# Four-layer attention and MLP network on four batches with context keys

A Trainium2 kernel in raw Bass, and a series of changes to it. Each change is traced through the code, then its result is given.

Five engine programs run side by side and are ordered only by hand-placed semaphores. The printed first layer walks 64 steps, 8 token tiles by 8 head pairs: the tensor engine forms scores from `Q0` and `K0`, the vector engine takes their row minimum, the scalar engine exponentiates, gpsimd normalises, and the weights are turned and applied to `V0`. The sync engine loads the inputs and rearranges the key and query parts from `HL` through the DRAM buffers `spare_k` and `spare_q` into partitions 0 to 95 of `K0` and `Q0`. Row 96 of `K0` carries the mask and row 96 of `Q0` carries ones, so one matmul over 97 partitions adds the mask to the scores. Later layers reuse the arena for merged key and value weights, and each MLP works on split high and low operands.

## The inputs

The reference program's inputs, by name, type and shape:

~~~text
x: float32 [4, 256, 256]
ctx_2048: float32 [4, 64, 256]
mask_BxS2_ik0: int32 [4, 64]
mask_BxS2_bf1: bool [4, 64]
L0_xattn_q_w: float32 [256, 256]
L0_xattn_q_b: float32 [256]
L0_xattn_kv_w: float32 [256, 512]
L0_xattn_kv_b: float32 [512]
L0_xattn_out_w: float32 [256, 256]
L0_xattn_out_b: float32 [256]
L0_xattn_postnorm_w: float32 [256]
L0_xattn_mlp_w1: float32 [256, 1024]
L0_xattn_mlp_b1: float32 [1024]
L0_xattn_mlp_w2: float32 [1024, 256]
L0_xattn_mlp_b2: float32 [256]
L1_xattn_ln1_scale: float32 [256]
L1_xattn_ln1_offset: float32 [256]
L1_xattn_wq1: float32 [256, 2048]
L1_xattn_bq1: float32 [2048]
L1_xattn_wk1: float32 [256, 2048]
L1_xattn_bk1: float32 [2048]
L1_xattn_wv1: float32 [256, 2048]
L1_xattn_bv1: float32 [2048]
L1_xattn_wo1: float32 [2048, 256]
L1_xattn_bo1: float32 [256]
L1_xattn_bias_k1: float32 [1, 1, 16, 128]
L1_xattn_bias_v1: float32 [1, 1, 16, 128]
L1_xattn_ln2_scale: float32 [256]
L1_xattn_ln2_offset: float32 [256]
L1_xattn_wq2: float32 [256, 2048]
L1_xattn_bq2: float32 [2048]
L1_xattn_wk2: float32 [256, 2048]
L1_xattn_bk2: float32 [2048]
L1_xattn_wv2: float32 [256, 2048]
L1_xattn_bv2: float32 [2048]
L1_xattn_wo2: float32 [2048, 256]
L1_xattn_bo2: float32 [256]
L1_xattn_bias_k2: float32 [1, 1, 16, 128]
L1_xattn_bias_v2: float32 [1, 1, 16, 128]
L1_xattn_ln_mlp_scale: float32 [256]
L1_xattn_ln_mlp_offset: float32 [256]
L1_xattn_w_fc1: float32 [256, 1024]
L1_xattn_b_fc1: float32 [1024]
L1_xattn_w_fc2: float32 [1024, 256]
L1_xattn_b_fc2: float32 [256]
L2_xattn_ln1_w: float32 [256]
L2_xattn_ln1_b: float32 [256]
L2_xattn_q_w: float32 [256, 256]
L2_xattn_q_b: float32 [256]
L2_xattn_k_w: float32 [256, 256]
L2_xattn_k_b: float32 [256]
L2_xattn_v_w: float32 [256, 256]
L2_xattn_v_b: float32 [256]
L2_xattn_cproj_w: float32 [256, 256]
L2_xattn_cproj_b: float32 [256]
L2_xattn_ln2_w: float32 [256]
L2_xattn_ln2_b: float32 [256]
L2_xattn_fc_w: float32 [256, 1024]
L2_xattn_fc_b: float32 [1024]
L2_xattn_proj_w: float32 [1024, 256]
L2_xattn_proj_b: float32 [256]
L3_xattn_ln1_scale: float32 [256]
L3_xattn_ln1_offset: float32 [256]
L3_xattn_wq1: float32 [256, 2048]
L3_xattn_bq1: float32 [2048]
L3_xattn_wk1: float32 [256, 2048]
L3_xattn_bk1: float32 [2048]
L3_xattn_wv1: float32 [256, 2048]
L3_xattn_bv1: float32 [2048]
L3_xattn_wo1: float32 [2048, 256]
L3_xattn_bo1: float32 [256]
L3_xattn_bias_k1: float32 [1, 1, 16, 128]
L3_xattn_bias_v1: float32 [1, 1, 16, 128]
L3_xattn_ln2_scale: float32 [256]
L3_xattn_ln2_offset: float32 [256]
L3_xattn_wq2: float32 [256, 2048]
L3_xattn_bq2: float32 [2048]
L3_xattn_wk2: float32 [256, 2048]
L3_xattn_bk2: float32 [2048]
L3_xattn_wv2: float32 [256, 2048]
L3_xattn_bv2: float32 [2048]
L3_xattn_wo2: float32 [2048, 256]
L3_xattn_bo2: float32 [256]
L3_xattn_bias_k2: float32 [1, 1, 16, 128]
L3_xattn_bias_v2: float32 [1, 1, 16, 128]
L3_xattn_ln_mlp_scale: float32 [256]
L3_xattn_ln_mlp_offset: float32 [256]
L3_xattn_w_fc1: float32 [256, 1024]
L3_xattn_b_fc1: float32 [1024]
L3_xattn_w_fc2: float32 [1024, 256]
L3_xattn_b_fc2: float32 [256]
~~~

## The kernel

This version passes the check below. Parts that the changes do not touch are left out, as marked.

~~~python
import numpy as np
from contextlib import ExitStack
import concourse.bass as bass
from concourse import mybir
F32 = mybir.dt.float32
F32R = mybir.dt.float32r
I32 = mybir.dt.int32
U8 = mybir.dt.uint8
ACT = mybir.ActivationFunctionType
ALU = mybir.AluOpType
AX = mybir.AxisListType
P = 128
D = 256
DH = D // P
B = 4
S = 256
C = 64
TOK = B * S
TILES = TOK // P
H = 16
PAIRS = H // 2
HD = 16
HK = 128
F = 1024
FT = F // P
KEYS0 = S + C
VO = HD + 1
MASKED = -1.0e30
WIDTH = 4 * D + 1
RING = 4
WO = 3 * D + 1
VT0 = 5
ATTN = [("L1", 1), ("L1", 2), ("L3", 1), ("L3", 2)]
COLS = {}
def _col(name, n):
    COLS[name] = (sum(w for _, w in COLS.values()), n)
# ... lines 37 to 57 left out
NCOLS = sum(w for _, w in COLS.values())
ROWS = ["L0_out_b", "L0_mlp_b2", "L1_b_fc2", "L2_cproj_b", "L2_proj_b", "L3_b_fc2"]
UPDATES = [("L0", TILES), ("M0", B), ("T0", TILES), ("T1", TILES), ("M1", B),
           ("L2", TILES), ("M2", B), ("T2", TILES), ("T3", TILES), ("M3", B)]
def rows_before(phase):
    n = 0
    for name, k in UPDATES:
        if name == phase:
            return n
        n += k
    return n
def norms_before(phase):
    n = 0
    for name, k in UPDATES[1:]:
        if name == phase:
            return n
        n += k
    return n
def build(nc, t):
    ctx = ExitStack()
    with ctx:
        def sb(name, shape, dt=F32):
            return ctx.enter_context(nc.sbuf_tensor(name, shape, dt))
        def sem(name):
            return ctx.enter_context(nc.semaphore(name))
# ... lines 83 to 95 left out
        def overlay(name, shape, dt):
            with nc.sbuf_tensor(name, shape, dt) as tile:
                return tile
        arena_r = overlay("arena_r", [P, 16384], F32R)
        arena = sb("arena", [P, 16384])
        A = arena[:, 0:8192].rearrange("p (d g r s k) -> p d g r s k", d=DH, g=2, r=PAIRS, s=4)
        VW = arena[:, 8192:16384].rearrange("p (b r n) -> p b r n", b=B, r=PAIRS)
# ... lines 103 to 110 left out
        HL = sb("HL", [P, DH, 2, KEYS0 + S], F32R)
        first_r = overlay("first_r", [P, 2 * 4 * KEYS0], F32R)
        K0 = first_r[:, :].rearrange("p (m j n) -> p m j n", m=2, j=4)
        PN = H * C + H
        prob = sb("prob", [P, 2, PN])
        wq = sb("wq", [P, 2, 2, D], F32R)
        VT = sb("VT", [P, 2, B * C])
        u = sb("u", [P, 2, D])
        vpart = sb("vpart", [P, 2, D])
        KC = arena[:, 9728:13824].rearrange("p (m b n) -> p m b n", m=4, b=B)
        VC = arena[:, 13824:14912].rearrange("p (b r e c) -> p b r e c", b=B, r=PAIRS, e=2)
# ... lines 122 to 140 left out
        KT = split_a[:, 0:4 * B * C].rearrange("p (k c n) -> p k c n", k=2, c=2)
# ... lines 142 to 154 left out
        mx = sb("mx", [P, 2, H])
        mx2 = sb("mx2", [P, 2, H])
        sm = sb("sm", [P, 2, H])
        rinv = sb("rinv", [P, 2, H])
# ... lines 159 to 165 left out
        ps = ctx.enter_context(nc.psum_tensor("ps", [P, 8, 512], F32))
        spare_k = nc.dram_tensor("spare_k", (B, 2, 2, P, KEYS0), F32).ap()
        spare_q = nc.dram_tensor("spare_q", (B, 2, 2, P, S), F32).ap()
        in_vec = sem("in_vec")
        in_vw0 = sem("in_vw0")
        in_kin = sem("in_kin")
        in_w0 = sem("in_w0")
        in_base = sem("in_base")
        in_w1 = sem("in_w1")
# ... lines 175 to 178 left out
        stored = sem("stored")
        pool_set = sem("pool_set")
        consts_ready = sem("consts_ready")
        mask_ready = sem("mask_ready")
        kvd_ready = sem("kvd_ready")
        xb_ready = sem("xb_ready")
        proj_ps = sem("proj_ps")
        proj_act = sem("proj_act")
        proj_dve = sem("proj_dve")
        s0_ps = sem("s0_ps")
        nb_ready = sem("nb_ready")
        p0_ready = sem("p0_ready")
        hl_out = [sem(f"hl_out{i}") for i in range(2)]
        in_k0 = [sem(f"in_k0_{i}") for i in range(2)]
        in_q0 = [sem(f"in_q0_{i}") for i in range(2)]
        q0_set = sem("q0_set")
        row_set = sem("row_set")
        w0_scaled = sem("w0_scaled")
        base_ps = sem("base_ps")
        base_copied = sem("base_copied")
        hl_ready = sem("hl_ready")
        v0_ps = sem("v0_ps")
        v0_ready = sem("v0_ready")
        pv0_ps = sem("pv0_ps")
        o0_ready = sem("o0_ready")
        rinv0_ready = sem("rinv0_ready")
        w0_pool = sem("w0_pool")
        t0_ps = sem("t0_ps")
        pt0_ready = sem("pt0_ready")
# ... lines 208 to 261 left out
        def col(name, i=0, n=1):
            at = COLS[name][0] + i
            return cols[:, at:at + n]
        PASSES = ((0, 0), (0, 1), (1, 0))
        HALF = H // 2 * C
        def up_slot(l, b, f):
            if l == 2 and b == 0:
                bank, half = ((2, 4, 5, 6)[f // 2], f % 2)
            else:
                bank, half = f // 2, f % 2
            return ps[:, bank, half * 256:(half + 1) * 256]
        TURN_M = ((7, 7), (5, 5), (4, 2), (5, 5))
        def turn_bank(l, b):
            return TURN_M[l][b] if b < 2 else 4
        JOBS = [("kc", m) for m in range(4)] + [("vc", b) for b in range(B)]
        NJ = len(JOBS)
        def step0(n):
            quad, s = n // 4, n % 4
            return quad // 4, 2 * (quad % 4) + s % 2, s // 2
        def base0_out(t):
            bank = 7 - t if t < 4 else 7
            return ps[:, bank, 0:S] if t % 2 else ps[:, bank, 0:KEYS0]
        def v0_out(b, j):
            if j < 2:
                return ps[:, 7 if b else 3, 256 * j:256 * j + 256]
            return ps[:, 7 if b else 2, 0:P]
        block = ctx.enter_context(nc.Block())
        SEQ = (0, 1, 3, 4)
        @block.sync
        def _(sp):
            sp.dma_start(w0, t["w0"]).then_inc(in_base, 16)
            sp.dma_start(kinT[:, :, 0, :], t["kinT"][:, :, 0, :]).then_inc(in_base, 16)
            sp.dma_start(cols[:, :], t["cols"]).then_inc(in_vec, 16)
            sp.dma_start(mask_i[:, :], t["mask_i"]).then_inc(in_vec, 16)
            sp.dma_start(mask_u[:, :], t["mask_u"]).then_inc(in_vec, 16)
            sp.dma_start(bo[:, :, :], t["bo"]).then_inc(in_vec, 16)
            sp.dma_start(arena[:, 10752:11264].rearrange("p (d n) -> p d n", d=DH), t["vw0"]).then_inc(in_vw0, 16)
            def load_mlp(l):
                if l > 0:
                    sp.wait_ge(rows_done, rows_before(f"M{l - 1}") + B)
                sp.dma_start(w1[:, :, :], t["w1"][l]).then_inc(in_w1, 16)
                sp.dma_start(w2[:, :, :], t["w2"][l]).then_inc(in_w2, 16)
            def load_keys(a):
                if a >= 2:
                    sp.wait_ge(wq_ready, (a - 1) * H)
                sp.dma_start(lnb[:, a % 2, :, 0:D], t["lnb"][a]).then_inc(in_ln, 16)
                for h in range(H):
                    n = a * H + h
                    if n >= RING:
                        sp.wait_ge(vw_ps, n - RING + 1)
                        sp.wait_ge(vpart_ready, n - RING + 1)
                    sp.dma_start(ring[:, n % RING, :], t["heads"][a, h]).then_inc(in_ring[n % RING], 16)
            def spread0(b, m):
                q = 2 * b + m
                for w, (spare, at) in enumerate(((spare_k, slice(0, KEYS0)), (spare_q, slice(KEYS0, KEYS0 + S)))):
                    sp.wait_ge(hl_ready, 2 * q + w + 1)
                    sp.dma_start(spare[b, m].rearrange("c p n -> p c n"), HL[:, m, :, at].bitcast(F32))\
                        .then_inc(hl_out[w], 16)
                if b >= 1:
                    sp.wait_ge(s0_ps, 16 * (b - 1) + 8 * m + 8)
                if q == 0:
                    sp.wait_ge(mask_ready, 1)
                    sp.wait_ge(row_set, 32)
                sp.dma_start(K0[96:97, m, :, 0:C].bitcast(F32),
                             mask0[96:97, b * C:(b + 1) * C].bitcast(F32).unsqueeze(1).broadcast_to([1, 4, C]))\
                    .then_inc(in_k0[m], 16)
                sp.wait_ge(hl_out[0], 16 * (q + 1))
                for block, part in enumerate((0, 1, 0)):
                    sp.dma_start(K0[32 * block:32 * block + 32, m, :, :].bitcast(F32),
                                 spare_k[b, m, part].rearrange("(j q) n -> q j n", j=4)).then_inc(in_k0[m], 16)
                sp.wait_ge(hl_out[1], 16 * (q + 1))
                for block, part in enumerate((0, 0, 1)):
                    for e in range(2):
                        at = 32 * block + 16 * e
                        sp.dma_start(Q0[at:at + 16, m, :, e, :].bitcast(F32),
                                     spare_q[b, m, part].rearrange("(j e q) n -> e q j n", j=4, e=2)[e])\
                            .then_inc(in_q0[m], 16)
            sp.wait_ge(q0_set, 1)
            sp.dma_start(K0[96:97, :, :, :].bitcast(F32).rearrange("p m j n -> p (m j n)"),
                         first_q[0:1, 0:2 * 4 * KEYS0].bitcast(F32)).then_inc(row_set, 16)
            sp.wait_ge(pool_set, 1)
            sp.dma_start(first_q[96:97, :].bitcast(F32).rearrange("p (k n) -> p k n", n=P),
                         ones[96:97, :].unsqueeze(1).broadcast_to([1, 32, P])).then_inc(row_set, 16)
            spread0(0, 0)
            sp.dma_start(kinT[:, :, 1:B, :], t["kinT"][:, :, 1:B, :]).then_inc(in_kin, 16)
            spread0(0, 1)
            sp.dma_start(ctxT[:, :, :, :], t["ctxT"]).then_inc(in_w0, 16)
            sp.dma_start(ow0, t["ow0"]).then_inc(in_w0, 16)
            sp.dma_start(x[:, :, :], t["x"]).then_inc(in_w0, 16)
            sp.dma_start(brow[:, :, :], t["brow"]).then_inc(in_w0, 16)
            load_mlp(0)
            for b in range(1, B):
                spread0(b, 0)
                spread0(b, 1)
            sp.wait_ge(s0_ps, TILES * PAIRS)
            load_keys(0)
            load_mlp(1)
            load_keys(1)
            sp.wait_ge(vw_ps, 2 * H)
            sp.wait_ge(vpart_ready, 2 * H)
            sp.dma_start(wp2, t["wp2"]).then_inc(in_l2, 16)
            sp.dma_start(vw2, t["vw2"]).then_inc(in_l2, 16)
            sp.wait_ge(rows_done, rows_before("M1"))
            sp.dma_start(ctxD, t["ctxD"]).then_inc(in_l2, 16)
            load_mlp(2)
            sp.wait_ge(rows_done, rows_before("M2"))
            load_keys(2)
            load_mlp(3)
            load_keys(3)
            for b in range(B):
                sp.wait_ge(rows_done, rows_before("M3") + b + 1)
                sp.dma_start(t["out"][b], x[:, 2 * b:2 * b + 2, :]).then_inc(stored, 16)
            sp.wait_ge(stored, 16 * B)
        @block.gpsimd
        def _(pool):
            g = nc.gpsimd
            g.memset(ones[:, :], 1.0).then_inc(pool_set, 1)
            g.memset(V0, 0.0).then_inc(pool_set, 1)
            g.memset(ident[:, :], 0.0).then_inc(pool_set, 1)
            g.memset(e16q[:, :], 0.0).then_inc(pool_set, 1)
            pool.wait_ge(pool_set, 4)
            g.affine_select(out=ident[:, :], in_=ident[:, :], compare_op=ALU.not_equal, fill=1.0,
                            base=0, pattern=[[-1, P]], channel_multiplier=1).then_inc(pool_set, 1)
            g.memset(e16q[:, :].rearrange("p (q r) -> p q r", q=4)[:, :, HD:HD + 1], 1.0).then_inc(pool_set, 1)
            g.memset(lnb[:, :, 1, D:D + 1], 1.0).then_inc(pool_set, 1)
            pool.wait_ge(pool_set, 7)
            g.memset(neg_half[:, :], -0.5).then_inc(consts_ready, 1)
            pool.wait_ge(consts_ready, 1)
            def add_row(dst, n, name):
                g.tensor_tensor(dst[:, n, :], x[:, n, :], brow[:, ROWS.index(name), :], ALU.add).then_inc(xb_ready, 1)
            pool.wait_ge(in_vec, 64)
            def keys(a, heads):
                scale, shift = lnb[:, a % 2, 0, 0:D], lnb[:, a % 2, 1, 0:D]
                for h in heads:
                    n = a * H + h
                    k = n % 2
                    if h == 0:
                        pool.wait_ge(in_ln, 16 * (a + 1))
                        g.tensor_tensor(shift, shift, scale, ALU.subtract).then_inc(g_ready, 1)
                    pool.wait_ge(in_ring[n % RING], 16 * (n // RING + 1))
                    if n >= 2:
                        pool.wait_ge(wq_ready, n - 1)
                    g.tensor_tensor(u[:, k, :], ring[:, n % RING, 512:768], scale, ALU.mult).then_inc(u_ready, 1)
                    pool.wait_ge(vpart_ready, n + 1)
                    if h == 0:
                        if a > 0:
                            pool.wait_ge(crow_ps, a)
                        g.tensor_copy(vacc[:, :], vpart[:, k, :]).then_inc(vacc_ready, 1)
                    else:
                        pool.wait_ge(vacc_ready, n)
                        g.tensor_tensor(vacc[:, :], vacc[:, :], vpart[:, k, :], ALU.add).then_inc(vacc_ready, 1)
            def split_weights(l, j):
                c, high = j // 2, j % 2 == 0
                part = slice(c % 2 * 512, c % 2 * 512 + 512)
                two = slice(2 * (c - 4), 2 * (c - 4) + 2)
                w = w1[:, c // 2, part] if c < 4 else w2[:, two, :]
                wH = w1H[:, c // 2, part] if c < 4 else w2H[:, two, :]
                wL = w1L[:, c // 2, part] if c < 4 else w2L[:, two, :]
                if j == 0:
                    pool.wait_ge(in_w1, 16 * (l + 1))
                if j == 8:
                    pool.wait_ge(in_w2, 16 * (l + 1))
                if high:
                    g.tensor_copy(wH, w).then_inc(w_step, 1)
                else:
                    pool.wait_ge(w_step, 8 * l + c + 1)
                    g.tensor_tensor(wL, w, wH.bitcast(F32), ALU.subtract).then_inc(w_split, 1)
            def power(phase, i, width):
                n, k = norms_before(phase) + i, i % 2
                pool.wait_ge(var_ready, n + 1)
                g.tensor_tensor(rstd[:, k, 0:width], var[:, k, 0:width], neg_half[:, 0:width], ALU.pow)\
                    .then_inc(rstd_ready, 1)
            for n in range(TILES * PAIRS):
                pool.wait_ge(rinv0_ready, n + 1)
                w = prob0[:, n % 4, :].rearrange("p (e c) -> p e c", e=2)
                g.tensor_tensor(w, w, rinv[:, n % 2, 0:2].unsqueeze(2).broadcast_to([P, 2, KEYS0]), ALU.mult)\
                    .then_inc(w0_pool, 1)
                if n == 4:
                    pool.wait_ge(in_w0, 16 * 4)
                if 4 <= n < TILES + 4:
                    add_row(x0, n - 4, "L0_out_b")
                if 24 <= n < 56 and n % 2 == 0:
                    split_weights(0, (n - 24) // 2)
                if n in (53, 55):
                    power("M0", (n - 53) // 2, 2)
            def first_norms(a):
                power(f"T{a}", 0, 1)
                power(f"T{a}", 1, 1)
            def tokens(a):
                for n in range(TILES):
                    k = n % 2
                    if n + 2 < TILES:
                        power(f"T{a}", n + 2, 1)
                    if n == 0:
                        pool.wait_ge(crow_ready, a + 1)
                    pool.wait_ge(z_ready, SEQ[a] * TILES + n + 1)
                    g.tensor_tensor(x[:, n, :], x[:, n, :], crow[:, :], ALU.add).then_inc(xb_ready, 1)
                    pool.wait_ge(rinv_ready, 8 * a + n + 1)
                    pm = prob[:, k, 0:HALF].rearrange("p (h c) -> p h c", c=C)
                    g.tensor_tensor(pm, pm, rinv[:, k, 0:H // 2].unsqueeze(2).broadcast_to([P, H // 2, C]), ALU.mult)\
                        .then_inc(p_ready, 1)
                    if a % 2 == 1:
# ... lines 464 to 467 left out
            def mlp_rows(l, name):
                for b in range(B):
                    if b + 2 < B:
                        power(f"M{l}", b + 2, 2)
                    for n in (2 * b, 2 * b + 1):
                        if l > 0:
                            pool.wait_ge(zm_ready, l * B + b + 1)
                        add_row(x, n, name)
                    for pair in range(FT // 2):
                        two = slice(2 * pair, 2 * pair + 2)
                        pool.wait_ge(hid_ready, (l * B + b) * FT + 2 * pair + 2)
                        g.tensor_tensor(hidL[:, (b + 1) % 2, two, :], hid[:, (b + 1) % 2, two, :], hidH[:, b % 2, two, :].bitcast(F32),
                                        ALU.subtract).then_inc(hidL_ready, 1)
                    if l == 1 and b == 1:
                        pool.wait_ge(rows_done, rows_before("M1"))
                        g.memset(arena[:, 9728:14912], 0.0).then_inc(kc_step, 1)
                        pool.wait_ge(kc_step, 1)
                        g.memset(VC[0:C, :, :, 0, HD:VO], 1.0).then_inc(kc_clear, 1)
                        pool.wait_ge(kc_clear, 1)
                        g.memset(VC[C:P, :, :, 1, HD:VO], 1.0).then_inc(kc_clear, 1)
                        pool.wait_ge(kc_clear, 2)
            pool.wait_ge(xb_ready, TILES)
            mlp_rows(0, "L0_mlp_b2")
            keys(0, range(2))
# ... lines 492 to 501 left out
            for n in range(TILES):
                if n + 2 < TILES:
                    power("L2", n + 2, 1)
                pool.wait_ge(z_ready, 2 * TILES + n + 1)
                add_row(x, n, "L2_cproj_b")
                if n >= 4:
                    for j in range(4 * n - 16, 4 * n - 12):
# ... lines 509 to 522 left out
        def _(pe):
            mm = nc.tensor.matmul
            def project():
                for n, (kind, i) in enumerate(JOBS):
# ... lines 527 to 529 left out
                    if kind == "kc":
                        for d in range(DH):
                            mm(o[:, 0:B * C], wp2[:, d, 512 + i * P:512 + (i + 1) * P], ctxT[:, 0, d, :],
                               start=(d == 0), stop=False)
                        mm(o[:, 0:B * C], e16q[:, :], mask2[:, :], start=False, stop=True).then_inc(proj_ps, 1)
                    else:
                        for d in range(DH):
                            m = mm(o[:, 0:D], ctxD[:, d, i, :], vw2[:, 0, d, :], start=(d == 0), stop=(d == 1))
                        m.then_inc(proj_ps, 1)
            def turn_m(l, b):
# ... lines 540 to 543 left out
                for d in range(DH):
                    for u in range(2):
                        at = d * 256 + u * P
                        last = nc.tensor.transpose(ps[:, turn_bank(l, b), at:at + P],
                                                   z[:, k, u, d * P:(d + 1) * P], ident[:, :])
                last.then_inc(zmT_ps, 1)
            def up(l, b, fs):
# ... lines 551 to 583 left out
            def attend0():
                N = TILES * PAIRS
                def base(t):
# ... lines 587 to 589 left out
                    for d in range(DH):
                        last = mm(base0_out(t), w0[:, w, d, m * P:(m + 1) * P], kinT[:, d, b, C * w:KEYS0],
                                  start=(d == 0), stop=(d == 1))
                    last.then_inc(base_ps, 1)
                def values_of(b, j):
                    o = v0_out(b, j)
                    if j < 2:
                        for v in range(2):
                            for d in range(DH):
                                at = C * j + v * P
                                last = mm(o[:, v * P:(v + 1) * P], kinT[:, d, b, at:at + P], vw0[:, d, :, j, :],
                                          start=(d == 0), stop=(d == 1))
                    else:
                        for d in range(DH):
                            mm(o[0:C, 0:P], kinT[:, d, b, S:KEYS0], vw0[:, d, :, 0, :], start=(d == 0), stop=(d == 1))
                            last = mm(o[C:P, 0:P], kinT[:, d, b, 0:C], vw0[:, d, :, 1, :], start=(d == 0), stop=(d == 1))
                    last.then_inc(v0_ps, 1)
                def scores(n):
                    b, r, u = step0(n)
                    m, j = r // 4, r % 4
                    if n == 0:
                        pe.wait_ge(row_set, 32)
                    if n % 8 == 0:
                        pe.wait_ge(in_k0[m], 64 * (b + 1))
                        pe.wait_ge(in_q0[m], 96 * (b + 1))
                    if n == 1:
                        pe.wait_ge(v0_ready, 3)
                    if n >= 2:
                        pe.wait_ge(p0_ready, n - 1)
                    for e in range(2):
                        last = mm(ps[:, 2 * (n % 2) + e, 0:KEYS0], Q0[0:97, m, j, e, u * P:(u + 1) * P],
                                  K0[0:97, m, j, :], start=True, stop=True)
                    last.then_inc(s0_ps, 1)
                def turn(n):
# ... lines 624 to 628 left out
                    for c in range(VT0):
                        last = nc.tensor.transpose(ps[:, 4 + c // 4, (c % 4) * P:(c % 4 + 1) * P],
                                                   prob0[:, n % 4, c * P:(c + 1) * P], ident[:, :])
                    last.then_inc(t0_ps, 1)
                def values(n):
# ... lines 634 to 645 left out
                def output(g):
                    if g == 0:
                        pe.wait_ge(in_w0, 16 * 4)
                    pe.wait_ge(o0_ready, 2 * (g // 2 + 1))
                    bank = 6 if g == TILES - 2 else 7
                    for d in range(DH):
                        last = mm(ps[:, bank, 256:512], oT0[:, g // 2 % 2, g % 2, d, :], ow0[:, d, :],
                                  start=(d == 0), stop=(d == 1))
                    last.then_inc(o_ps, 1)
                def aside(step, b):
                    more = b + 1 < B
                    t = 4 * (b + 1)
                    if step == 0 and more:
                        pe.wait_ge(in_kin, 16)
                        pe.wait_ge(v0_ready, 3 * b + 3)
                        base(t)
# ... lines 662 to 690 left out
                for j in range(3):
                    values_of(0, j)
                pe.wait_ge(consts_ready, 1)
                for i in range(N + 4):
                    if i < N:
# ... lines 696 to 765 left out
            def tokens(a, seq):
                base = seq * TILES
                pe.wait_ge(a_act, H * (a + 1))
                def constant_row():
                    pe.wait_ge(vacc_ready, H * (a + 1))
                    pe.wait_ge(vw_act, H * (a + 1))
                    pe.wait_ge(vw_dve, H * (a + 1))
                    mm(ps[:, 6, 0:D], ones[:, :], vacc[:, :], start=True, stop=False)
                    mm(ps[:, 6, 0:D], ones[0:1, :], bo[:, a, :], start=False, stop=True).then_inc(crow_ps, 1)
                def scores(g):
                    n, k, b = base + g, g % 2, g // 2
                    pe.wait_ge(h_ready, n + 1)
                    if g >= 1:
                        pe.wait_ge(s_used, n)
                    sl = slice(2 * (b % 2), 2 * (b % 2) + 2)
                    for half in range(2):
                        cols_of = slice(4 * half, 4 * half + 4)
                        for d in range(DH):
                            last = mm(ps[:, half, :], hT[:, k, d, 0:P],
                                      A[:, d, b // 2, cols_of, sl, :].rearrange("p r s k -> p r (s k)"),
                                      start=(d == 0), stop=(d == 1))
                        last.then_inc(s_half if half == 0 else s_ps, 1)
# ... lines 788 to 850 left out
                def scores(g):
                    k, b = g % 2, g // 2
                    pe.wait_ge(q_ready, g + 1)
                    for m in range(4):
                        last = mm(ps[:, m, 0:4 * C], qT2[:, k, m, :], KC[:, m, b, :], start=True, stop=True)
                    last.then_inc(s_ps, 1)
# ... lines 857 to 872 left out
                def output(g):
                    pe.wait_ge(oT_ready, g + 1)
                    for d in range(DH):
                        last = mm(ps[:, 3, 256:512], oT[:, g % 2, d, :], vw2[:, 1, d, :], start=(d == 0), stop=(d == 1))
                    last.then_inc(o_ps, 1)
# ... lines 878 to 963 left out
                                cols[at, c:c + 1])
                return last
            ov = o[:, 0:D].rearrange("p (r e c) -> p r e c", r=PAIRS, e=2)
            copy(VC[0:C, i, :, 0, 0:HD], ov[0:C, :, 0, :], None)
            return copy(VC[C:P, i, :, 1, 0:HD], ov[C:P, :, 1, :], None)
        @block.scalar
        def _(act):
            a_ = nc.scalar.activation
            def copy(out, in_, bias):
                if bias is None:
                    return a_(out, in_, ACT.Copy)
                return a_(out, in_, ACT.Identity, bias=bias)
            act.wait_ge(pool_set, 1)
            a_(mx2[:, 0, 0:1], ones[:, 0:1], ACT.Exp)
            act.wait_ge(in_vec, 64)
            def base0(t):
                m, w = t // 2 % 2, t % 2
                b, at = t // 4, slice(KEYS0, KEYS0 + S) if w else slice(0, KEYS0)
                act.wait_ge(base_ps, t + 1)
                if b >= 1:
                    act.wait_ge(hl_out[w], 16 * (2 * (b - 1) + m + 1))
                if t == 1:
                    act.wait_ge(w0_scaled, 2)
                a_(HL[:, m, 0, at], base0_out(t), ACT.Identity,
                   bias=qb0[:, m:m + 1] if w else col("L0_k_b", m)).then_inc(base_copied, 1)
            def values_of0(b, j):
                act.wait_ge(v0_ps, 3 * b + max(j, 1) + 1)
                o = v0_out(b, j)
                if j < 2:
                    last = a_(V0[:, b, 3 * j:3 * j + 2, :, HD * j:HD * j + HD],
                              o.rearrange("p (t r c) -> p t r c", t=2, r=PAIRS), ACT.Copy)
                else:
                    a_(V0[0:C, b, 2, :, 0:HD], o[0:C, 0:P].rearrange("p (r c) -> p r c", r=PAIRS), ACT.Copy)
                    last = a_(V0[C:P, b, 2, :, HD:2 * HD], o[C:P, 0:P].rearrange("p (r c) -> p r c", r=PAIRS), ACT.Copy)
                last.then_inc(v0_ready, 1)
            def exp0(n):
# ... lines 1000 to 1004 left out
                for e in range(2):
                    last = a_(prob0[:, n % 4, e * KEYS0:(e + 1) * KEYS0], ps[:, 2 * (n % 2) + e, 0:KEYS0], ACT.Exp,
                              bias=nb[:, n % 2, e:e + 1], scale=-1.0, accum_out=sm[:, n % 2, e:e + 1])
                last.then_inc(p0_ready, 1)
            def values0(half):
                b, d = half // 2, half % 2
                act.wait_ge(pv0_ps, 4 * (half + 1))
                if b >= 2 and d == 0:
                    act.wait_ge(o_ps, 2 * (b - 1))
                a_(oT0[:, b % 2, :, d, :], ps[:, 6, 0:2 * P].rearrange("p (u n) -> p u n", u=2), ACT.Identity,
                   bias=col("L0_v_b", d)).then_inc(o0_ready, 1)
            def turned_o(n, bias, at):
                k = n % 2
                act.wait_ge(oT_ps, n + 1)
                for d in range(DH):
                    last = a_(oT[:, k, d, :], ps[:, 7, at + d * P:at + (d + 1) * P], ACT.Identity, bias=col(bias, d))
                last.then_inc(oT_ready, 1)
            MLP = (("L0_postnorm_w", "zero", "L0_mlp_b1", ACT.Gelu_apprx_tanh),
# ... lines 1023 to 1025 left out
            def turned_m(l, b):
# ... lines 1027 to 1029 left out
                for dst in (hT, hH):
                    for d in range(DH):
                        last = a_(dst[:, k, d, :], ps[:, turn_bank(l, b), d * 256:(d + 1) * 256], ACT.Identity,
                                  scale=col(scale, d), bias=col(offset, d))
                last.then_inc(hm_ready, 1)
            def gelus(l, b, fs):
                n = l * B + b
                _, _, bias, gelu = MLP[l]
                for f in fs:
                    if f % 2 == 0:
                        act.wait_ge(f1_ps, n * FT + f + 2)
                    a_(hidH[:, b % 2, f, :], up_slot(l, b, f), gelu, bias=col(bias, f))
                    a_(hid[:, (b + 1) % 2, f, :], up_slot(l, b, f), gelu, bias=col(bias, f)).then_inc(hid_ready, 1)
                    if f == FT // 2 - 1 and 1 <= b < B - 1:
                        turned_m(l, b + 1)
            N = TILES * PAIRS
            for t in range(4):
                base0(t)
            act.wait_ge(consts_ready, 1)
            for j in range(3):
                values_of0(0, j)
            for i in range(N + 4):
                step, b = i % 16, i // 16
                if i < N:
                    exp0(i)
                if b + 1 < B:
                    if step in (0, 2, 8, 10):
                        base0(4 * (b + 1) + (0, 2, 8, 10).index(step))
                    elif step == 12:
                        values_of0(b + 1, 0)
                        values_of0(b + 1, 1)
# ... lines 1061 to 1071 left out
            def plus_one(n, bank=7):
                act.wait_ge(zT_ps, n + 1)
                a_(hT[:, n % 2, :, 0:P], ps[:, bank, 0:D].rearrange("p (d n) -> p d n", d=DH), ACT.Identity,
                   bias=ones[:, 0:1]).then_inc(h_ready, 1)
            def scaled(n, scale, offset, bank=7):
                k = n % 2
                act.wait_ge(zT_ps, n + 1)
                for d in range(DH):
                    last = a_(hT[:, k, d, 0:P], ps[:, bank, d * P:(d + 1) * P], ACT.Identity,
                              scale=col(scale, d), bias=col(offset, d))
                last.then_inc(h_ready, 1)
            def mlp(l):
                for b in range(1, B):
                    if b >= 2:
                        act.wait_ge(f2_ps, l * B + b - 1)
                    gelus(l, b, range(FT))
            def keys(a, seq):
# ... lines 1089 to 1091 left out
                for step in range(H + 1):
                    n = a * H + step
                    k = n % 2
                    if step < H:
                        act.wait_ge(kv_ps, n + 1)
                        if n >= 2:
                            act.wait_ge(a_ps, n - 1)
                        a_(KT[:, k, 0, :], ps[:, k, 0:B * C], ACT.Identity, bias=kvd[:, 0, n:n + 1]).then_inc(k_ready, 1)
                        if n >= 2:
                            act.wait_ge(vw_ps, n - 1)
                        a_(VT[:, k, :], ps[:, k, 256:512], ACT.Identity, bias=kvd[:, 1, n:n + 1]).then_inc(v_ready, 1)
                        if n >= 2:
                            act.wait_ge(vacc_ready, n - 1)
                        a_(vpart[:, k, :], ring[:, n % RING, WO:WO + D], ACT.Copy, scale=col(f"{l}_bias_v{i}", step))\
                            .then_inc(vpart_ready, 1)
                    if step >= 1:
# ... lines 1108 to 1110 left out
                        slots = slice(0, 4, 3) if h % 2 == 0 else slice(1, 3)
                        a_(A[:, :, :, h // 2, slots, :].rearrange("p d g s k -> p (d g) s k"),
                           ps[:, 2 + k, :].rearrange("p (dg s k) -> p dg s k", dg=4, s=2), ACT.Copy).then_inc(a_act, 1)
                        act.wait_ge(vw_ps, n + 1)
# ... lines 1115 to 1118 left out
            def tokens(a, seq):
                base = seq * TILES
                scale = float(HK) ** -0.5
                def turned_p(g):
                    n, k = base + g, g % 2
                    act.wait_ge(pT_ps, n + 1)
                    for half in range(2):
                        last = a_(pT[:, k, 4 * half:4 * half + 4, :],
                                  ps[:, 3 + half, :].rearrange("p (c n) -> p c n", c=4), ACT.Copy)
                    last.then_inc(pT_act, 1)
                for g in range(TILES):
                    n, k = base + g, g % 2
                    act.wait_ge(sub_half, 8 * a + g + 1)
                    a_(prob[:, k, 0:HALF], prob[:, k, 0:HALF], ACT.Exp, scale=scale).then_inc(e_half, 1)
                    if g >= 1:
                        turned_p(g - 1)
                    act.wait_ge(s_used, n + 1)
                    a_(prob[:, k, H * C:PN], mx2[:, k, :], ACT.Exp, scale=-scale)
                    a_(prob[:, k, HALF:H * C], prob[:, k, HALF:H * C], ACT.Exp, scale=scale).then_inc(e_ready, 1)
                    if g + 1 < TILES:
                        plus_one(base + g + 1)
# ... lines 1140 to 1195 left out
        def _(dve):
            v = nc.vector
            steps = [0]
            def link(ins):
                steps[0] += 1
                ins.then_inc(dve_step, 1)
                dve.wait_ge(dve_step, steps[0])
            def copy(out, in_, bias):
                if bias is None:
                    return v.tensor_copy(out, in_)
                return v.tensor_scalar(out, in_, bias, None, ALU.add)
            v.memset(Q0[0:96, :, :, :, :].bitcast(F32), 0.0).then_inc(q0_set, 1)
            dve.wait_ge(in_base, 32)
            v.tensor_scalar(w0[:, 1, :, :], w0[:, 1, :, :], -1.0 / HD, None, ALU.mult).then_inc(w0_scaled, 1)
# ... lines 1210 to 1218 left out
            def split0(t):
                m, w = t // 2 % 2, t % 2
                at = slice(KEYS0, KEYS0 + S) if w else slice(0, KEYS0)
                dve.wait_ge(base_copied, t + 1)
                v.scalar_tensor_tensor(HL[:, m, 1, at], base0_out(t),
                                       qb0[:, m:m + 1] if w else col("L0_k_b", m), HL[:, m, 0, at].bitcast(F32),
                                       ALU.add, ALU.subtract).then_inc(hl_ready, 1)
            for t in range(4):
                split0(t)
            def max0(n):
                dve.wait_ge(s0_ps, n + 1)
                if n >= 2:
                    dve.wait_ge(p0_ready, n - 1)
                j = 2 * (n % 2)
                v.tensor_reduce(nb[:, n % 2, :], ps[:, j:j + 2, 0:KEYS0], AX.X, ALU.min).then_inc(nb_ready, 1)
            def copy0(n):
                dve.wait_ge(t0_ps, n + 1)
                if n >= 4:
                    dve.wait_ge(pv0_ps, (n - 4) // 2 + 1)
                v.tensor_copy(pT0[:, n % 4, :, :].rearrange("p c n -> p (c n)"),
                              ps[:, 4:6, :].rearrange("p q n -> p (q n)")[:, 0:VT0 * P]).then_inc(pt0_ready, 1)
            def invert0(n):
                k = n % 2
                dve.wait_ge(p0_ready, n + 1)
                if n >= 2:
                    dve.wait_ge(w0_pool, n - 1)
                v.reciprocal(rinv[:, k, 0:2], sm[:, k, 0:2]).then_inc(rinv0_ready, 1)
            def rows0(g):
                dve.wait_ge(o_ps, g + 1)
                dve.wait_ge(xb_ready, g + 1)
                bank = 6 if g == TILES - 2 else 7
                v.tensor_tensor(x0[:, g, :], ps[:, bank, 256:512], x0[:, g, :], ALU.add).then_inc(rows_done, 1)
            def spread(src, k, u, rms):
                if rms:
                    link(v.tensor_tensor_reduce(sq[:, 0:D], src, src, 1.0 / D, 0.0, ALU.mult, ALU.add, mv[:, k, u, 1:2]))
                else:
                    link(v.bn_stats(stat[:, k, u, :], src))
                    link(v.bn_aggr(mv[:, k, u, :], stat[:, k, u, :]))
                return v.tensor_scalar(var[:, k, u:u + 1], mv[:, k, u, 1:2], 1e-6 if rms else 1e-5, None, ALU.add)
            def normalise(dst, src, k, u, rms):
                if rms:
                    return v.tensor_scalar(dst, src, rstd[:, k, u:u + 1], None, ALU.mult)
                return v.tensor_scalar(dst, src, mv[:, k, u, 0:1], rstd[:, k, u:u + 1], ALU.subtract, ALU.mult)
            def mlp_spread(l, b):
                src, rms = (x0, True) if l == 0 else (x, False)
                for u in range(2):
                    last = spread(src[:, 2 * b + u, :], b % 2, u, rms)
                last.then_inc(var_ready, 1)
# ... lines 1267 to 1277 left out
            def mlp_split(l, b):
                dve.wait_ge(hm_ready, l * B + b + 1)
                v.tensor_tensor(hL[:, b % 2, :, :], hT[:, b % 2, :, :], hH[:, b % 2, :, :].bitcast(F32), ALU.subtract)\
                    .then_inc(hs_ready, 1)
            N = TILES * PAIRS
# ... lines 1283 to 1319 left out
            def keys_rest(a, h):
                n = a * H + h
                dve.wait_ge(v_ready, n + 1)
                v.scalar_tensor_tensor(KT[:, n % 2, 1, :], ps[:, n % 2, 0:B * C], kvd[:, 0, n:n + 1],
                                       KT[:, n % 2, 0, :].bitcast(F32), ALU.add, ALU.subtract).then_inc(k_rest, 1)
            def mlp(l):
                base = l * B
                def add(b):
                    dve.wait_ge(f2_ps, base + b + 1)
                    dve.wait_ge(xb_ready, TILES * XB_AT[f"M{l}"] + 2 * b + 2)
                    v.tensor_tensor(x[:, 2 * b:2 * b + 2, :], ps[:, 5:7, 0:D], x[:, 2 * b:2 * b + 2, :], ALU.add)\
                        .then_inc(rows_done, 1)
# ... lines 1332 to 1350 left out
            def first_z2():
                tile_spread(0)
                tile_spread(1)
                for g in range(2):
                    tile_z("L2", 2 * TILES + g, g)
                    tile_spread(g + 2)
# ... lines 1357 to 1370 left out
            def tile_spread(g):
                spread(x[:, g, :], g % 2, 0, False).then_inc(var_ready, 1)
            def tile_z(phase, n, g):
                k = g % 2
                if n >= 2:
                    dve.wait_ge(zT_ps, n - 1)
                dve.wait_ge(rstd_ready, norms_before(phase) + g + 1)
                normalise(z[:, k, 0, :], x[:, g, :], k, 0, False).then_inc(z_ready, 1)
# ... lines 1379 to 1386 left out
                    def of(stats, half):
                        return stats[:, k, part[half]].unsqueeze(2).broadcast_to([P, H // 2, C])
# ... lines 1389 to 1410 left out
                def add(g):
                    dve.wait_ge(o_ps, TILES + base + g + 1)
                    dve.wait_ge(xb_ready, TILES * XB_AT[f"T{a}"] + g + 1)
                    v.tensor_tensor(x[:, g, :], ps[:, 6, 0:D], x[:, g, :], ALU.add).then_inc(rows_done, 1)
# ... lines 1415 to 1439 left out
            def attend2(seq):
# ... lines 1441 to 1446 left out
                def queries(g):
                    dve.wait_ge(q_ps, g + 1)
                    v.tensor_tensor(qT2[:, g % 2, :, :], ps[:, 4, :].rearrange("p (m n) -> p m n", m=4),
                                    col("L2_q_b", 0, 4).unsqueeze(2).broadcast_to([P, 4, P]), ALU.add)\
                        .then_inc(q_ready, 1)
                def values(g):
# ... lines 1453 to 1457 left out
                    v.tensor_tensor(on[:, k, :].rearrange("p (q h c) -> p q h c", q=2, h=PAIRS), o[:, :, :, 0:HD],
                                    rk.unsqueeze(3).broadcast_to([P, 2, PAIRS, HD]), ALU.mult).then_inc(on_ready, 1)
                tile_z("L2", base + 2, 2)
                queries(0)
# ... lines 1462 to 1496 left out
            XB_AT = {"M0": 1, "T0": 2, "T1": 3, "M1": 4, "L2": 5, "M2": 6, "T2": 7, "T3": 8, "M3": 9}
# ... lines 1498 to 1512 left out
def _halves(w):
    return np.ascontiguousarray(np.asarray(w).reshape(-1, P, w.shape[-1]).transpose(1, 0, 2))
def _padded(w):
    out = np.zeros((w.shape[0], H, 32), w.dtype)
    out[:, :, :HD] = w.reshape(w.shape[0], H, HD)
    return out.reshape(w.shape[0], H * 32)
def _padded_bias(v, row16):
    out = np.zeros((H, 32), v.dtype)
    out[:, :HD] = v.reshape(H, HD)
    out[:, HD] = row16
    return out.reshape(4, P).T
# ... lines 1524 to 1577 left out
def kernel(**inputs):
# ... lines 1579 to 1582 left out
    for name, a in _layout(inputs).items():
        a = np.ascontiguousarray(a)
        arrays[f"in_{name}_dram"] = a
        t[name] = nc.dram_tensor(f"in_{name}_dram", a.shape, mybir.dt.from_np(a.dtype), kind="ExternalInput").ap()
# ... lines 1587 to 1589 left out
    out = nc.dram_tensor("out_0_dram", (B, S, D), F32, kind="ExternalOutput").ap()
# ... lines 1591 to 1595 left out
~~~

## The check

Each version is built for the chip and then run in the instruction-level simulator with its race detector on. The run must end, and the outputs must be finite and agree with the reference within bounds. A version can fail by a data race (a PSUM bank conflict among them), a semaphore race, a deadlock, NaN or inf, wrong values, a read of memory that it has not written, or a refusal by the build. The simulator fills memory that was never written with NaN and refuses most reads of bytes that still belong to an earlier tile.

## Change 1, to the kernel above

~~~diff
--- before.py
+++ after.py
@@ -321,7 +321,7 @@
                     sp.wait_ge(s0_ps, 16 * (b - 1) + 8 * m + 8)
                 if q == 0:
                     sp.wait_ge(mask_ready, 1)
-                    sp.wait_ge(row_set, 32)
+                    sp.wait_ge(row_set, 16)
                 sp.dma_start(K0[96:97, m, :, 0:C].bitcast(F32),
                              mask0[96:97, b * C:(b + 1) * C].bitcast(F32).unsqueeze(1).broadcast_to([1, 4, C]))\
                     .then_inc(in_k0[m], 16)
~~~

The change lowers the wait on `row_set` in `spread0` from 32 to 16, ahead of the first copy of `mask0` into row 96 of `K0`. Two things are to be checked: whether `row_set` at 16 implies that the whole fill of `K0[96:97]` has landed before that copy writes there, and whether the ones in `first_q[96:97]` have landed before `scores` reads `Q0`.

`row_set` is raised by two sync copies. The first fills `K0[96:97, :, :, :]` from `first_q[0:1, 0:2 * 4 * KEYS0]`, 2 x 4 x 320 = 2560 zeros. The second fills `first_q[96:97, :]` with 32 x 128 = 4096 ones. Each ends in `.then_inc(row_set, 16)`, and only `sp.wait_ge(pool_set, 1)` stands between them, so both can be in flight and the total is 32.

The Trainium skill, "DMA: Bandwidth & Descriptors", states that a copy's increments come from engines that finish independently, and that two copies in flight on one semaphore can fill each other's count. A value of 16 can therefore come from either copy. The copy of `mask0` into `K0[96:97, m, :, 0:C]` can then start while zeros for that row are still to land, and a late zero overwrites the mask.

In `scores`, `pe.wait_ge(row_set, 32)` still needs every increment of both copies, so the ones are in place for `Q0`. The wait in `spread0` has two possible satisfiers, which is a semaphore race.

Verdict: it fails with a semaphore race.

Result: the version failed with a semaphore race.

~~~text
SemaphoreRace: SP (I-69) waits for semaphore $132 row_set >= 16, which can be met by SP (I-60) (incremented it to 16) and also by SP (I-62) (incremented it to 32): on hardware the wait may pass after either.
~~~

## Change 2, to the kernel above

~~~diff
--- before.py
+++ after.py
@@ -192,7 +192,6 @@
         in_k0 = [sem(f"in_k0_{i}") for i in range(2)]
         in_q0 = [sem(f"in_q0_{i}") for i in range(2)]
         q0_set = sem("q0_set")
-        row_set = sem("row_set")
         w0_scaled = sem("w0_scaled")
         base_ps = sem("base_ps")
         base_copied = sem("base_copied")
@@ -296,6 +295,11 @@
             sp.dma_start(mask_u[:, :], t["mask_u"]).then_inc(in_vec, 16)
             sp.dma_start(bo[:, :, :], t["bo"]).then_inc(in_vec, 16)
             sp.dma_start(arena[:, 10752:11264].rearrange("p (d n) -> p d n", d=DH), t["vw0"]).then_inc(in_vw0, 16)
+            sp.dma_start(kinT[:, :, 1:B, :], t["kinT"][:, :, 1:B, :]).then_inc(in_kin, 16)
+            sp.dma_start(ctxT[:, :, :, :], t["ctxT"]).then_inc(in_w0, 16)
+            sp.dma_start(ow0, t["ow0"]).then_inc(in_w0, 16)
+            sp.dma_start(x[:, :, :], t["x"]).then_inc(in_w0, 16)
+            sp.dma_start(brow[:, :, :], t["brow"]).then_inc(in_w0, 16)
             def load_mlp(l):
                 if l > 0:
                     sp.wait_ge(rows_done, rows_before(f"M{l - 1}") + B)
@@ -321,7 +325,7 @@
                     sp.wait_ge(s0_ps, 16 * (b - 1) + 8 * m + 8)
                 if q == 0:
                     sp.wait_ge(mask_ready, 1)
-                    sp.wait_ge(row_set, 32)
+                    sp.wait_ge(consts_ready, 1)
                 sp.dma_start(K0[96:97, m, :, 0:C].bitcast(F32),
                              mask0[96:97, b * C:(b + 1) * C].bitcast(F32).unsqueeze(1).broadcast_to([1, 4, C]))\
                     .then_inc(in_k0[m], 16)
@@ -330,18 +334,14 @@
                     sp.dma_start(K0[32 * block:32 * block + 32, m, :, :].bitcast(F32),
                                  spare_k[b, m, part].rearrange("(j q) n -> q j n", j=4)).then_inc(in_k0[m], 16)
                 sp.wait_ge(hl_out[1], 16 * (q + 1))
+                if q == 0:
+                    sp.wait_ge(q0_set, 1)
                 for block, part in enumerate((0, 0, 1)):
                     for e in range(2):
                         at = 32 * block + 16 * e
                         sp.dma_start(Q0[at:at + 16, m, :, e, :].bitcast(F32),
                                      spare_q[b, m, part].rearrange("(j e q) n -> e q j n", j=4, e=2)[e])\
                             .then_inc(in_q0[m], 16)
-            sp.wait_ge(q0_set, 1)
-            sp.dma_start(K0[96:97, :, :, :].bitcast(F32).rearrange("p m j n -> p (m j n)"),
-                         first_q[0:1, 0:2 * 4 * KEYS0].bitcast(F32)).then_inc(row_set, 16)
-            sp.wait_ge(pool_set, 1)
-            sp.dma_start(first_q[96:97, :].bitcast(F32).rearrange("p (k n) -> p k n", n=P),
-                         ones[96:97, :].unsqueeze(1).broadcast_to([1, 32, P])).then_inc(row_set, 16)
             spread0(0, 0)
             sp.dma_start(kinT[:, :, 1:B, :], t["kinT"][:, :, 1:B, :]).then_inc(in_kin, 16)
             spread0(0, 1)
@@ -380,11 +380,14 @@
             g.memset(ident[:, :], 0.0).then_inc(pool_set, 1)
             g.memset(e16q[:, :], 0.0).then_inc(pool_set, 1)
             pool.wait_ge(pool_set, 4)
+            g.memset(K0[96:97, :, :, :].bitcast(F32), 0.0).then_inc(pool_set, 1)
+            g.memset(Q0[96:97, :, :, :, :].bitcast(F32), 1.0).then_inc(pool_set, 1)
+            pool.wait_ge(pool_set, 6)
             g.affine_select(out=ident[:, :], in_=ident[:, :], compare_op=ALU.not_equal, fill=1.0,
                             base=0, pattern=[[-1, P]], channel_multiplier=1).then_inc(pool_set, 1)
             g.memset(e16q[:, :].rearrange("p (q r) -> p q r", q=4)[:, :, HD:HD + 1], 1.0).then_inc(pool_set, 1)
             g.memset(lnb[:, :, 1, D:D + 1], 1.0).then_inc(pool_set, 1)
-            pool.wait_ge(pool_set, 7)
+            pool.wait_ge(pool_set, 9)
             g.memset(neg_half[:, :], -0.5).then_inc(consts_ready, 1)
             pool.wait_ge(consts_ready, 1)
             def add_row(dst, n, name):
@@ -607,8 +610,6 @@
                 def scores(n):
                     b, r, u = step0(n)
                     m, j = r // 4, r % 4
-                    if n == 0:
-                        pe.wait_ge(row_set, 32)
                     if n % 8 == 0:
                         pe.wait_ge(in_k0[m], 64 * (b + 1))
                         pe.wait_ge(in_q0[m], 96 * (b + 1))
~~~

The change fills row 96 of `K0` and `Q0` with gpsimd memsets instead of DMAs, drops `row_set`, and adds loads of `kinT`, `ctxT`, `ow0`, `x` and `brow` after `vw0`. Two things are to be checked: whether `consts_ready` orders both memsets before the `mask0` copy and `scores`, and whether every write of the loaded buffers has landed when `in_kin` and `in_w0` release their readers.

`pool_set` counts four memsets, the two row-96 memsets, `affine_select` and two more memsets: 9. `pool.wait_ge(pool_set, 9)` precedes the memset that raises `consts_ready`. `spread0` waits for `consts_ready` before the `mask0` copy, and `scores` waits for 64 on `in_k0[m]`, four copies issued behind that wait. The row fills are ordered.

`kinT[:, :, 1:B, :]` now has two loads: the new one after `vw0` and the old one after `spread0(0, 0)`. Each adds 16, so `in_kin` ends at 32. In `aside`, step 0 waits with `pe.wait_ge(in_kin, 16)` and runs `base(t)` with t = 4, whose matmuls read `kinT` for batch 1. The early load alone meets 16, while the second write to the same bytes can be under way: a data race. Both loads carry the same input, so a chip whose early load had landed would read equal bytes.

`in_w0` is doubled too, 8 x 16 = 128 against waits for `16 * 4`. Its readers, gpsimd at `n == 4` and `output`, come after step 0, so `kinT` is met first.

Verdict: it fails with a data race.

Result: the version failed with a data race.

~~~text
RaceCondition: Single-core race (core 0)
READ(arena) without proper synchronization with prior op WRITE(arena) that updates in_kin to 32, but this READ only waited on in_kin >= 16. The prior op is SDMA packets on HWDGE queue of SP (qSPDynamicHW) engines 0,1,2,3,4,5,6,7,8,9,10,11,12,13,14,15 (#24 on engine 0).
Prior Instruction I-83 :  SP DMACopy out=[dt.float32@arena_set+2368:[[16384, 128], [1280, 2], [1, 960]]] in=[dt.float32@in_kinT_dram_set+320:[[1280, 256], [1, 1], [1, 960]]] queue=qSPDynamicHW mode=Copy oob_is_err=True cce_op=AluOpType.bypass single_packet=False ant_dge_precooked=False  update:S[in_kin]+=16
[cut]
~~~

## Change 3, to the kernel above

~~~diff
--- before.py
+++ after.py
@@ -607,8 +607,6 @@
                 def scores(n):
                     b, r, u = step0(n)
                     m, j = r // 4, r % 4
-                    if n == 0:
-                        pe.wait_ge(row_set, 32)
                     if n % 8 == 0:
                         pe.wait_ge(in_k0[m], 64 * (b + 1))
                         pe.wait_ge(in_q0[m], 96 * (b + 1))
@@ -973,8 +971,6 @@
                 if bias is None:
                     return a_(out, in_, ACT.Copy)
                 return a_(out, in_, ACT.Identity, bias=bias)
-            act.wait_ge(pool_set, 1)
-            a_(mx2[:, 0, 0:1], ones[:, 0:1], ACT.Exp)
             act.wait_ge(in_vec, 64)
             def base0(t):
                 m, w = t // 2 % 2, t % 2
~~~

The change removes the tensor engine's wait on `row_set` in `scores` and the scalar engine's opening `Exp` of `ones` into `mx2`, with its `pool_set` wait. Two things are to be checked: whether the `in_k0` and `in_q0` waits imply that both row-96 fills have landed, and whether every remaining scalar access to `ones` and `V0` is ordered after the gpsimd memsets.

In `spread0(0, 0)` the first copy that raises `in_k0[0]`, that of `mask0`, stands behind `sp.wait_ge(row_set, 32)`. Each row-96 fill adds 16 to `row_set`, so 32 needs both. `scores(0)` has m = 0 and waits for 64 on `in_k0[0]` and 96 on `in_q0[0]`: four `K0` copies and six `Q0` copies, all issued after that wait. The next copies on these semaphores, in `spread0(1, 0)`, wait for `s0_ps` at 8 and cannot make up the count. Both fills have landed.

`ones`, `V0`, `ident`, `e16q`, `affine_select`, the second `e16q` memset and `lnb` raise `pool_set` seven times. `pool.wait_ge(pool_set, 7)` precedes the memset that raises `consts_ready`. The scalar engine runs `act.wait_ge(consts_ready, 1)` before `values_of0` writes `V0`, and `plus_one`, which reads `ones[:, 0:1]`, is defined only after the pair loop. The four `base0` calls ahead of that wait write `HL`. The removed `Exp` put one constant into column 0 of slot 0 of `mx2`, while `tokens` reads all 16 columns of a slot per tile, which another write must fill. No data is lost.

Verdict: it passes the check.

Result: the version passed the check.

## Change 4, to the kernel above

~~~diff
--- before.py
+++ after.py
@@ -192,7 +192,6 @@
         in_k0 = [sem(f"in_k0_{i}") for i in range(2)]
         in_q0 = [sem(f"in_q0_{i}") for i in range(2)]
         q0_set = sem("q0_set")
-        row_set = sem("row_set")
         w0_scaled = sem("w0_scaled")
         base_ps = sem("base_ps")
         base_copied = sem("base_copied")
@@ -321,7 +320,7 @@
                     sp.wait_ge(s0_ps, 16 * (b - 1) + 8 * m + 8)
                 if q == 0:
                     sp.wait_ge(mask_ready, 1)
-                    sp.wait_ge(row_set, 32)
+                    sp.wait_ge(consts_ready, 1)
                 sp.dma_start(K0[96:97, m, :, 0:C].bitcast(F32),
                              mask0[96:97, b * C:(b + 1) * C].bitcast(F32).unsqueeze(1).broadcast_to([1, 4, C]))\
                     .then_inc(in_k0[m], 16)
@@ -330,18 +329,14 @@
                     sp.dma_start(K0[32 * block:32 * block + 32, m, :, :].bitcast(F32),
                                  spare_k[b, m, part].rearrange("(j q) n -> q j n", j=4)).then_inc(in_k0[m], 16)
                 sp.wait_ge(hl_out[1], 16 * (q + 1))
+                if q == 0:
+                    sp.wait_ge(q0_set, 1)
                 for block, part in enumerate((0, 0, 1)):
                     for e in range(2):
                         at = 32 * block + 16 * e
                         sp.dma_start(Q0[at:at + 16, m, :, e, :].bitcast(F32),
                                      spare_q[b, m, part].rearrange("(j e q) n -> e q j n", j=4, e=2)[e])\
                             .then_inc(in_q0[m], 16)
-            sp.wait_ge(q0_set, 1)
-            sp.dma_start(K0[96:97, :, :, :].bitcast(F32).rearrange("p m j n -> p (m j n)"),
-                         first_q[0:1, 0:2 * 4 * KEYS0].bitcast(F32)).then_inc(row_set, 16)
-            sp.wait_ge(pool_set, 1)
-            sp.dma_start(first_q[96:97, :].bitcast(F32).rearrange("p (k n) -> p k n", n=P),
-                         ones[96:97, :].unsqueeze(1).broadcast_to([1, 32, P])).then_inc(row_set, 16)
             spread0(0, 0)
             sp.dma_start(kinT[:, :, 1:B, :], t["kinT"][:, :, 1:B, :]).then_inc(in_kin, 16)
             spread0(0, 1)
@@ -380,11 +375,14 @@
             g.memset(ident[:, :], 0.0).then_inc(pool_set, 1)
             g.memset(e16q[:, :], 0.0).then_inc(pool_set, 1)
             pool.wait_ge(pool_set, 4)
+            g.memset(K0[96:97, :, :, :].bitcast(F32), 0.0).then_inc(pool_set, 1)
+            g.memset(Q0[96:97, :, :, :, :].bitcast(F32), 1.0).then_inc(pool_set, 1)
+            pool.wait_ge(pool_set, 6)
             g.affine_select(out=ident[:, :], in_=ident[:, :], compare_op=ALU.not_equal, fill=1.0,
                             base=0, pattern=[[-1, P]], channel_multiplier=1).then_inc(pool_set, 1)
             g.memset(e16q[:, :].rearrange("p (q r) -> p q r", q=4)[:, :, HD:HD + 1], 1.0).then_inc(pool_set, 1)
             g.memset(lnb[:, :, 1, D:D + 1], 1.0).then_inc(pool_set, 1)
-            pool.wait_ge(pool_set, 7)
+            pool.wait_ge(pool_set, 9)
             g.memset(neg_half[:, :], -0.5).then_inc(consts_ready, 1)
             pool.wait_ge(consts_ready, 1)
             def add_row(dst, n, name):
@@ -607,8 +605,6 @@
                 def scores(n):
                     b, r, u = step0(n)
                     m, j = r // 4, r % 4
-                    if n == 0:
-                        pe.wait_ge(row_set, 32)
                     if n % 8 == 0:
                         pe.wait_ge(in_k0[m], 64 * (b + 1))
                         pe.wait_ge(in_q0[m], 96 * (b + 1))
~~~

The change fills row 96 of `K0` and `Q0` with gpsimd memsets instead of DMAs, removes `row_set`, and moves the `q0_set` wait to the first writes of `Q0`. Two things are to be checked: whether `consts_ready` implies that both memsets are complete before the `mask0` copy, and whether `in_k0` and `in_q0` order `scores` after every write of the `K0` and `Q0` rows it reads.

`ones`, `V0`, `ident` and `e16q` bring `pool_set` to 4, the memsets of `K0[96:97, :, :, :]` and `Q0[96:97, :, :, :, :]` to 6, and `affine_select` and the memsets of `e16q` and `lnb` to 9. `pool.wait_ge(pool_set, 9)` therefore needs all nine before the memset of `neg_half` raises `consts_ready`. At `q == 0`, `sp.wait_ge(consts_ready, 1)` stands before the copy of `mask0`, so both row-96 memsets are complete there.

`in_k0[m]` takes 16 from the mask copy and 16 from each of three 32-row copies, 64 a batch. `in_q0[m]` takes 3 x 2 x 16 = 96. `scores` waits for `64 * (b + 1)` and `96 * (b + 1)`, hence for every copy. The vector memset of `Q0[0:96, :, :, :, :]` is finished before the first `Q0` copy through `sp.wait_ge(q0_set, 1)`. Row 96 is covered by `consts_ready`, which the sync engine has already waited for and the tensor engine waits for before its loop. Copies of a later batch wait on `s0_ps`, so no row changes under a read.

Verdict: it passes the check.

Result: the version passed the check.

## Change 5, on top of change 4

~~~diff
--- before.py
+++ after.py
@@ -969,8 +969,6 @@
                 if bias is None:
                     return a_(out, in_, ACT.Copy)
                 return a_(out, in_, ACT.Identity, bias=bias)
-            act.wait_ge(pool_set, 1)
-            a_(mx2[:, 0, 0:1], ones[:, 0:1], ACT.Exp)
             act.wait_ge(in_vec, 64)
             def base0(t):
                 m, w = t // 2 % 2, t % 2
~~~

The change removes the scalar engine's opening wait on `pool_set` and its `Exp` of `ones` into `mx2`. Two things are to be checked: whether every remaining scalar use of `ones` and `V0` follows the gpsimd memsets through `consts_ready`, and whether `mx2[:, 0, 0:1]` is written by another instruction before anything reads it.

The remaining printed scalar accesses are the writes of `V0` in `values_of0` and the read of `ones[:, 0:1]` as the bias in `plus_one`. `act.wait_ge(consts_ready, 1)` stands directly before the first `values_of0(0, j)`, and `plus_one` is defined after the pair loop, so its calls come later still. Ahead of the wait run four `base0` calls, which write `HL`. `consts_ready` is raised by the memset of `neg_half`, issued after `pool.wait_ge(pool_set, 9)`. The nine increments before it include the memsets of `ones` and `V0`, and 9 needs every one. Both uses are ordered.

`mx2` is 2 slots of 16 columns. The removed `Exp` wrote the constant e into one of those 32 columns. The reader in `tokens`, `a_(prob[:, k, H * C:PN], mx2[:, k, :], ACT.Exp, scale=-scale)`, takes all 16 columns of a slot after `act.wait_ge(s_used, n + 1)`. Slot 0 serves tiles 0, 2, 4 and 6, so head 0 needs a value per tile, which one constant never was. Column 0 is filled by another write, and nothing read is lost.

Verdict: it passes the check.

Result: the version passed the check.

## Change 6, on top of change 5

~~~diff
--- before.py
+++ after.py
@@ -192,6 +192,7 @@
         in_k0 = [sem(f"in_k0_{i}") for i in range(2)]
         in_q0 = [sem(f"in_q0_{i}") for i in range(2)]
         q0_set = sem("q0_set")
+        k0_mask = sem("k0_mask")
         w0_scaled = sem("w0_scaled")
         base_ps = sem("base_ps")
         base_copied = sem("base_copied")
@@ -295,6 +296,11 @@
             sp.dma_start(mask_u[:, :], t["mask_u"]).then_inc(in_vec, 16)
             sp.dma_start(bo[:, :, :], t["bo"]).then_inc(in_vec, 16)
             sp.dma_start(arena[:, 10752:11264].rearrange("p (d n) -> p d n", d=DH), t["vw0"]).then_inc(in_vw0, 16)
+            sp.dma_start(kinT[:, :, 1:B, :], t["kinT"][:, :, 1:B, :]).then_inc(in_kin, 16)
+            sp.dma_start(ctxT[:, :, :, :], t["ctxT"]).then_inc(in_w0, 16)
+            sp.dma_start(ow0, t["ow0"]).then_inc(in_w0, 16)
+            sp.dma_start(x[:, :, :], t["x"]).then_inc(in_w0, 16)
+            sp.dma_start(brow[:, :, :], t["brow"]).then_inc(in_w0, 16)
             def load_mlp(l):
                 if l > 0:
                     sp.wait_ge(rows_done, rows_before(f"M{l - 1}") + B)
@@ -338,12 +344,7 @@
                                      spare_q[b, m, part].rearrange("(j e q) n -> e q j n", j=4, e=2)[e])\
                             .then_inc(in_q0[m], 16)
             spread0(0, 0)
-            sp.dma_start(kinT[:, :, 1:B, :], t["kinT"][:, :, 1:B, :]).then_inc(in_kin, 16)
             spread0(0, 1)
-            sp.dma_start(ctxT[:, :, :, :], t["ctxT"]).then_inc(in_w0, 16)
-            sp.dma_start(ow0, t["ow0"]).then_inc(in_w0, 16)
-            sp.dma_start(x[:, :, :], t["x"]).then_inc(in_w0, 16)
-            sp.dma_start(brow[:, :, :], t["brow"]).then_inc(in_w0, 16)
             load_mlp(0)
             for b in range(1, B):
                 spread0(b, 0)
@@ -370,13 +371,13 @@
         @block.gpsimd
         def _(pool):
             g = nc.gpsimd
-            g.memset(ones[:, :], 1.0).then_inc(pool_set, 1)
-            g.memset(V0, 0.0).then_inc(pool_set, 1)
-            g.memset(ident[:, :], 0.0).then_inc(pool_set, 1)
-            g.memset(e16q[:, :], 0.0).then_inc(pool_set, 1)
-            pool.wait_ge(pool_set, 4)
             g.memset(K0[96:97, :, :, :].bitcast(F32), 0.0).then_inc(pool_set, 1)
             g.memset(Q0[96:97, :, :, :, :].bitcast(F32), 1.0).then_inc(pool_set, 1)
+            pool.wait_ge(pool_set, 2)
+            g.memset(ident[:, :], 0.0).then_inc(pool_set, 1)
+            g.memset(ones[:, :], 1.0).then_inc(pool_set, 1)
+            g.memset(e16q[:, :], 0.0).then_inc(pool_set, 1)
+            g.memset(V0, 0.0).then_inc(pool_set, 1)
             pool.wait_ge(pool_set, 6)
             g.affine_select(out=ident[:, :], in_=ident[:, :], compare_op=ALU.not_equal, fill=1.0,
                             base=0, pattern=[[-1, P]], channel_multiplier=1).then_inc(pool_set, 1)
@@ -429,15 +430,14 @@
                 pool.wait_ge(var_ready, n + 1)
                 g.tensor_tensor(rstd[:, k, 0:width], var[:, k, 0:width], neg_half[:, 0:width], ALU.pow)\
                     .then_inc(rstd_ready, 1)
+            pool.wait_ge(in_w0, 16 * 4)
             for n in range(TILES * PAIRS):
                 pool.wait_ge(rinv0_ready, n + 1)
                 w = prob0[:, n % 4, :].rearrange("p (e c) -> p e c", e=2)
                 g.tensor_tensor(w, w, rinv[:, n % 2, 0:2].unsqueeze(2).broadcast_to([P, 2, KEYS0]), ALU.mult)\
                     .then_inc(w0_pool, 1)
-                if n == 4:
-                    pool.wait_ge(in_w0, 16 * 4)
-                if 4 <= n < TILES + 4:
-                    add_row(x0, n - 4, "L0_out_b")
+                if n < TILES:
+                    add_row(x0, n, "L0_out_b")
                 if 24 <= n < 56 and n % 2 == 0:
                     split_weights(0, (n - 24) // 2)
                 if n in (53, 55):
~~~

The change issues five input loads before the spreads, reorders the gpsimd memsets, declares `k0_mask`, and starts the `x0` row additions at the first pair. Two things are to be checked: whether the destinations of the earlier loads hold nothing still in use, and whether the bytes of `x0` are free, and `x` and `brow` loaded, when `add_row` first runs.

The five loads follow seven opening loads, ahead of any sync wait, and the old ones are gone: `in_kin` still ends at 16 and `in_w0` at 64. `kinT[:, :, 1:B, :]` takes batches 1 to 3, beside the slice of batch 0. `w0`, `vw0`, `V0`, `HL`, `K0` and `Q0` are still used during the 64 pairs, when `x`, `brow`, `ow0` and `ctxT` already hold data in the version it starts from, so they share no bytes.

`pool.wait_ge(in_w0, 16 * 4)` now precedes the loop and needs all four loads, none of which waits for gpsimd. `add_row(x0, 0, ...)` follows `rinv0_ready` at 1. `prob0`, `rinv`, `K0` and `Q0`, at work in pairs 0 to 3, are still at work in pairs 12 to 63, when `x0` already held rows for `rows0`; its bytes are separate.

The memsets add 2, then 4 more behind `pool.wait_ge(pool_set, 2)`, then 3 with `affine_select`: 9 before `consts_ready`, which the scalar engine awaits before writing `V0`. `k0_mask` is never used.

Verdict: it passes the check.

Result: the version passed the check.

## Change 7, on top of change 4

~~~diff
--- before.py
+++ after.py
@@ -370,13 +370,13 @@
         @block.gpsimd
         def _(pool):
             g = nc.gpsimd
-            g.memset(ones[:, :], 1.0).then_inc(pool_set, 1)
-            g.memset(V0, 0.0).then_inc(pool_set, 1)
-            g.memset(ident[:, :], 0.0).then_inc(pool_set, 1)
-            g.memset(e16q[:, :], 0.0).then_inc(pool_set, 1)
-            pool.wait_ge(pool_set, 4)
             g.memset(K0[96:97, :, :, :].bitcast(F32), 0.0).then_inc(pool_set, 1)
             g.memset(Q0[96:97, :, :, :, :].bitcast(F32), 1.0).then_inc(pool_set, 1)
+            pool.wait_ge(pool_set, 2)
+            g.memset(ident[:, :], 0.0).then_inc(pool_set, 1)
+            g.memset(ones[:, :], 1.0).then_inc(pool_set, 1)
+            g.memset(e16q[:, :], 0.0).then_inc(pool_set, 1)
+            g.memset(V0, 0.0).then_inc(pool_set, 1)
             pool.wait_ge(pool_set, 6)
             g.affine_select(out=ident[:, :], in_=ident[:, :], compare_op=ALU.not_equal, fill=1.0,
                             base=0, pattern=[[-1, P]], channel_multiplier=1).then_inc(pool_set, 1)
~~~

The change puts the gpsimd memsets of row 96 of `K0` and `Q0` first and reorders those of `ident`, `ones`, `e16q` and `V0` behind them. Two things are to be checked: whether the scalar engine's wait for `pool_set` at 1 implies that `ones[:, 0:1]` is written before its `Exp` reads it, and whether `pool_set` at 6 covers `ident` and `e16q` before their next writes.

The gpsimd program now raises `pool_set` in this order: `K0[96:97, :, :, :]` to 1, `Q0[96:97, :, :, :, :]` to 2, then `pool.wait_ge(pool_set, 2)`, then `ident` to 3, `ones` to 4, `e16q` to 5 and `V0` to 6. The scalar program begins with `act.wait_ge(pool_set, 1)` and then `a_(mx2[:, 0, 0:1], ones[:, 0:1], ACT.Exp)`. Nothing else holds it.

The value 1 is reached when the `K0` memset is complete. At that moment gpsimd can still be held at its wait for 2, with `ident` and then `ones` yet to be issued. The `Exp` can therefore read column 0 of `ones` before any write to it. On a chip the stray value goes only into one column of `mx2` in place of a constant that carries no input, so no result depends on it; the check still refuses the read.

`pool.wait_ge(pool_set, 6)` needs all six memsets, so `ident` and `e16q` are complete before `affine_select` and the second `e16q` memset. That place holds, but the read of unwritten `ones` stands.

Verdict: it reads memory that it has not written, or goes out of bounds.

Result: the version read memory that it had not written, or went out of bounds.

~~~text
RuntimeError: Attempt to read data for sbuf tensor ones (id: 11) accessed memory that's uninitialized
~~~
